# A change to a kernel

A Trainium2 kernel in raw Bass. Each change is traced through the code before it is run; then its result is given, and at the end why.

## The inputs

The reference program's inputs, by name, type and shape:

~~~text
x: float32 [3125, 256]
src: int32 [50000]
dst: int32 [50000]
L0_gnn_W1_l: float32 [256, 256]
L0_gnn_W1_r: float32 [256, 256]
L0_gnn_b1: float32 [256]
L0_gnn_W2_l: float32 [256, 256]
L0_gnn_W2_r: float32 [256, 256]
L0_gnn_b2: float32 [256]
L0_ffn_router_w: float32 [8, 256]
L0_ffn_w1: float32 [8, 256, 256]
L0_ffn_b1: float32 [8, 256]
L0_ffn_w2: float32 [8, 256, 256]
L0_ffn_b2: float32 [8, 256]
~~~

## The kernel

This version passes the check below. Parts that the changes do not touch are left out, as marked.

~~~python
from contextlib import ExitStack
import concourse.bass as bass
from concourse import mybir
F32 = mybir.dt.float32
F16 = mybir.dt.float16
I32 = mybir.dt.int32
U32 = mybir.dt.uint32
ALU = mybir.AluOpType
ACT = mybir.ActivationFunctionType
AX = mybir.AxisListType
RMAX = bass.bass_isa.ReduceOp.max
P = 128
EPS = 1e-5
EXPONENT_AT = 23
def build(nc, x, src, dst, w1l, w1r, b1, w2l, w2r, b2, router_w, ew1, eb1, ew2, eb2, out):
    N, D = x.shape
    E = src.shape[0]
    KD = D // P
    NT = -(-N // P)
    LAST = N - (NT - 1) * P
    WD = 4
    KEYS = NT * WD
    GW = 8
    HALF = 4
    TILE_GROUPS = P // (GW * WD)
    NW = -(-N // (GW * WD)) * GW
    NGROUP = NW // GW
    WPP = 112
    NG = NW // WPP
    PARTS = ((0, 4), (4, NG))
    RUN = 125
    FIRSTS = 4
    CHUNK = FIRSTS * RUN
    NCH = E // CHUNK
    ALL_COLS = 400
    ALL_ROWS = E // ALL_COLS
    AC = NT * P
    NE = router_w.shape[0]
    TOPK = 2
    BATCH = 4
    AHEAD = BATCH - 1
    NB = (NT + AHEAD) // BATCH
    RING8 = 2 * BATCH
    REGION = N + P + (-(N + P)) % 16
    MAX_TILES = (TOPK * N) // P + NE
    MIN_TILES = (TOPK * N) // P
    YS_TILES = MAX_TILES + 1
    SPARE = YS_TILES - MIN_TILES
    MIN_PAIRS = (TOPK * N) // P // 2
    NTAB = MAX_TILES + 6
# ... lines 51 to 53 left out
    with ExitStack() as ctx:
        def sb(name, shape, dt):
            return ctx.enter_context(nc.sbuf_tensor(name, shape, dt))
        def sem(name):
            return ctx.enter_context(nc.semaphore(name))
        bank = [ctx.enter_context(nc.psum_tensor(f"bank{i}", [P, 512], F32)) for i in range(4, 8)]
        counts_ps = ctx.enter_context(nc.psum_tensor("counts_ps", [P, 4, 512], F32))
        z1_dram = nc.dram_tensor("z1_dram", (NT * P, D), F32, kind="Internal").ap()
        z2_dram = nc.dram_tensor("z2_dram", (NT * P, D), F32, kind="Internal").ap()
        y2_dram = nc.dram_tensor("y2_dram", (NT * P, 2 * D), F16, kind="Internal").ap()
        u_dram = nc.dram_tensor("u_dram", (NT * P, D), F32, kind="Internal").ap()
        xs_dram = nc.dram_tensor("xs_dram", (NE * REGION, D), F32, kind="Internal").ap()
        ys_dram = nc.dram_tensor("ys_dram", ((YS_TILES + SPARE) * P, D), F32, kind="Internal").ap()
# ... lines 67 to 81 left out
        rows = sb("rows", [P, 4 * D], F32)
        xt, nrm, nrm_t, zi = (rows[:, k * D:(k + 1) * D] for k in range(4))
        zt = sb("zt", [P, D], F32)
        yo = sb("yo", [P, 2 * D], F16)
# ... lines 86 to 102 left out
        STEP = 4
        STEPS = ALL_COLS // STEP
# ... lines 105 to 109 left out
        def early(shape, dt, parts=P):
            n = 1 if dt is F16 else 2
            for d in shape:
                n *= d
            a = adj_flat[0:parts, used[0]:used[0] + n].bitcast(dt)
            used[0] += n + n % 2
            assert used[0] <= NT * AC - AC
            return a.rearrange("p (a b) -> p a b", b=shape[1]) if len(shape) == 2 else a
# ... lines 118 to 150 left out
        def later(shape, dt, flat=onehots, used=oh_used):
            n = 1
            for d in shape:
                n *= d
            a = flat[:, used[0]:used[0] + 2 * n].bitcast(dt)
            used[0] += 2 * n
            if len(shape) == 2:
                a = a.rearrange("p (a b) -> p a b", b=shape[1])
            if len(shape) == 3:
                a = a.rearrange("p (a b c) -> p a b c", b=shape[1], c=shape[2])
            return a
# ... lines 162 to 176 left out
        before = later([BATCH + 1, NE], F32)
# ... lines 178 to 189 left out
        FREE_TILES = 2 * KD * D // P
        ew1_sb, ew2_sb, eb_sb = (adj[:, n * NE:(n + 1) * NE, 0:2 * KD * D].bitcast(F32) for n in range(3))
        assert 3 * NE <= NT and KD == 2
        def ew(of, e, k):
            return of[:, bass.ds(e, 1), k * D:(k + 1) * D].rearrange("p a n -> p (a n)")
# ... lines 195 to 197 left out
        def expert(shape, dt):
            n = 2
            for d in shape:
                n *= d
            if moe_used[0] % AC == 0:
                moe_used[0] += 2 * KD * D
            if moe_used[0] // AC != (moe_used[0] + n - 1) // AC:
                moe_used[0] = (moe_used[0] // AC + 1) * AC + 2 * KD * D
            assert moe_used[0] % AC + n <= AC
            return later(shape, dt, adj_flat, moe_used)
        def expert_y(shape, dt):
            a = later(shape, dt, y_flat, y_used)
            assert y_used[0] <= NT * 2 * D
            return a
        xe = [expert([D], F32) for _ in range(2)]
        xe_t = [expert([D], F32) for _ in range(2)]
        hb = [expert([D], F32) for _ in range(2)]
        ge = [expert([D], F32) for _ in range(2)]
        ge_t = [expert([D], F32) for _ in range(2)]
        ye = [expert([D], F32) for _ in range(2)]
        zero_t = expert_y([D], F32)
        cnt = expert([NE], F32)
        end_i = expert([NE], I32)
        nt_i = expert([NE], I32)
        nt_f = expert([NE], F32)
        cum = [expert([NE], F32) for _ in range(4)]
        jump = expert([NE], F32)
        first_row = expert([NE], F32)
        iota_j = key_t[:, 0:2 * NTAB].bitcast(I32)
        jf = expert([NTAB], F32)
        tab_e = expert([NTAB], F32)
        tab_r = expert([NTAB], F32)
        past = expert([NTAB], F32)
        past_all = expert([NE - 1, NTAB], F32)
        stay_all = expert([NE - 1, NTAB], F32)
        stay = expert([NTAB], F32)
        tab_ei = expert([NTAB // 2], I32)
        tab_ef = expert([NTAB], F32)
        tab_ri = expert([NTAB], I32)
        npair_i = expert([2], I32)
        ends_i = expert([2], I32)
        slots_f = expert([NB * BATCH * TOPK], F32)
        moved = expert([NB * BATCH * TOPK], F32)
        slots_y = expert([NB * BATCH, TOPK], U32)
        place_f = [expert([NB * BATCH * TOPK], F32) for _ in range(2)]
        RING = 3
        assert (NT - 1) % RING == 0
        yg = expert_y([RING * TOPK, D], F32)
        ug = expert_y([RING, D], F32)
        og = expert_y([RING, D], F32)
        gix = expert([RING, TOPK], U32)
        names = ["edges_in", "x_in", "w_in", "consts", "iota", "first_ge", "firsts", "chunk_ix", "chunk_in", "start_ix",
                 "run_in", "keys", "keys_tr", "keys_in", "onehot", "counted", "adj_in", "wsq", "wnorm", "wsum", "wroot",
                 "scaled", "var_in", "rstd_in", "normed", "nrm_tr", "nrm_t_in", "projected", "hi_in", "yz_in", "z_out",
                 "agg", "z_in", "h_in", "y2_out", "zx_taken", "sums_free", "logits_in", "tok_free", "node_in", "pad_ok", "flag_in", "flag_all",
                 "tri_in", "rw_in", "u_ready", "u_out", "logits", "top", "expd", "masks", "prefix", "slots",
                 "flag_out", "all_in", "all_free", "all_keys", "all_onehot", "all_counted", "all_open", "all_window", "all_kept",
                 "all_done", "deg_eq", "deg_counted", "all_degrees", "held", "pool_held", "pool_step", "z1_in", "table", "ends", "padded", "ys_padded", "zeros", "ew_in", "xe_in", "xe_tr", "xe_t_in", "hid", "hb_in", "ge_in", "ge_tr",
                 "ge_t_in", "ye_ps", "ye_in", "ye_out", "gix_in", "yg_in", "ug_in", "og_in", "og_out"]
        S = {n: sem(n) for n in names}
        NQ = 5
        y2_in = [sem(f"y2_in{c}") for c in range(NQ)]
        chain = sem("dve_chain")
        chunk_in = [sem(f"chunk_in{q}") for q in range(2)]
        run_in = [sem(f"run_in{q}") for q in range(2)]
        scattered = [sem(f"scattered{q}") for q in range(2)]
        xe_in = [sem(f"xe_in{h}") for h in range(2)]
        ye_out = [sem(f"ye_out{h}") for h in range(2)]
        sum_out_of = [sem(f"sum_out{q}") for q in range(RING)]
        yg_in = [sem(f"yg_in{q}") for q in range(RING)]
        ug_in = [sem(f"ug_in{q}") for q in range(RING)]
        block = ctx.enter_context(nc.Block())
        runs_src = src[0:E].rearrange("(p c) -> p c", c=RUN)
        runs_dst = dst[0:E].rearrange("(p c) -> p c", c=RUN)
        chunks = dst.rearrange("(p c) -> p c", c=CHUNK)
        runs_of_dst = dst.rearrange("(p c) -> p c", c=RUN)
        def tile_rows(ap, t):
            return ap[bass.ds(t * P, P), :]
        def pad_experts(engine, of):
            engine.wait_ge(S["ends"], 1)
            engine.wait_ge(S["zeros"], 1)
            for e in of:
                end = engine.value_load(end_i[0:1, e:e + 1], min_val=e * REGION, max_val=e * REGION + N)
                engine.dma_start(xs_dram[bass.ds(end, P), :], zero_t).then_inc(S["padded"], 16)
        @block.sync
        def _(sp):
            sp.dma_start(dchunk, chunks).then_inc(S["edges_in"], 16)
            sp.dma_start(dnext[0:NCH - 1, 0:1], chunks[1:NCH, 0:1]).then_inc(S["edges_in"], 16)
            sp.dma_start(xt[:, :], x[0:P, :]).then_inc(S["x_in"], 16)
            for to, (l, r) in ((w, (w1l, w1r)), (w2_early, (w2l, w2r))):
                sp.dma_start(to[:, :, 0:D], l.rearrange("(k p) n -> p k n", p=P)).then_inc(S["w_in"], 16)
                sp.dma_start(to[:, :, D:2 * D], r.rearrange("(k p) n -> p k n", p=P)).then_inc(S["w_in"], 16)
            for b, v in ((b1b, b1), (b2b, b2)):
                sp.dma_start(b[:, :], v.rearrange("(a n) -> a n", a=1).to_broadcast((P, D))).then_inc(S["w_in"], 16)
            sp.wait_ge(S["normed"], 1)
            sp.dma_start(xt[:, :], x[P:2 * P, :]).then_inc(S["x_in"], 16)
            with sp.Fori(1, NT - 2) as t:
                sp.wait_ge(S["normed"], t + 1)
                sp.dma_start(xt[:, :], tile_rows(x, t + 1)).then_inc(S["x_in"], 16)
                sp.wait_ge(S["z1_in"], t)
                sp.dma_start(tile_rows(z1_dram, t - 1), zt[:, :]).then_inc(S["z_out"], 16)
            sp.wait_ge(S["pad_ok"], 1)
            sp.dma_start(xt[0:LAST, :], x[(NT - 1) * P:N, :]).then_inc(S["x_in"], 16)
            for t in range(NT - 3, NT):
                sp.wait_ge(S["z1_in"], t + 1)
                sp.dma_start(z1_dram[t * P:(t + 1) * P, :], zt[:, :]).then_inc(S["z_out"], 16)
            sp.wait_ge(S["flag_out"], 1)
            with sp.If(sp.value_load(flag_i[0:1, 0:1], min_val=0, max_val=1) == 1):
                sp.wait_ge(S["projected"], NT)
                sp.wait_ge(S["adj_in"], NGROUP)
                sp.dma_start(edge_i, dst.rearrange("(p c) -> p c", c=ALL_COLS)).then_inc(S["all_in"], 16)
                sp.wait_ge(S["all_free"], 1)
                sp.dma_start(edge_i, src.rearrange("(p c) -> p c", c=ALL_COLS)).then_inc(S["all_in"], 16)
                sp.wait_ge(S["all_done"], 1)
            sp.wait_ge(S["projected"], NT)
            sp.dma_start(w[:, :, 0:D], w2l.rearrange("(k p) n -> p k n", p=P)).then_inc(S["w_in"], 16)
            sp.dma_start(w[:, :, D:2 * D], w2r.rearrange("(k p) n -> p k n", p=P)).then_inc(S["w_in"], 16)
            sp.wait_ge(S["z_out"], 16 * NT)
            sp.dma_start(zi[:, :], z1_dram[0:P, :]).then_inc(S["z_in"], 16)
            with sp.Fori(0, NT - 1) as t:
                sp.wait_ge(S["h_in"], t + 1)
                sp.dma_start(zi[:, :], tile_rows(z1_dram, t + 1)).then_inc(S["z_in"], 16)
                sp.wait_ge(S["yz_in"], t + 1 + NT)
                sp.dma_start(tile_rows(z2_dram, t), zt[:, :]).then_inc(S["y2_out"], 16)
                sp.dma_start(tile_rows(y2_dram, t), yo[:, :]).then_inc(S["y2_out"], 16)
            sp.wait_ge(S["yz_in"], 2 * NT)
            sp.dma_start(z2_dram[(NT - 1) * P:, :], zt[:, :]).then_inc(S["y2_out"], 16)
            sp.dma_start(y2_dram[(NT - 1) * P:, :], yo[:, :]).then_inc(S["y2_out"], 16)
            sp.wait_ge(S["y2_out"], 32 * NT)
            y2v = y2_dram.rearrange("(t p) c -> p t c", p=P)
            for c in range(NQ):
                sp.dma_start(y[:, NT // NQ * c:NT // NQ * (c + 1), 0:2 * D], y2v[:, NT // NQ * c:NT // NQ * (c + 1), :]
                             ).then_inc(y2_in[c], 16)
                if c == 0:
                    sp.dma_start(zi[:, :], z2_dram[0:P, :]).then_inc(S["z_in"], 16)
                    sp.dma_start(xt[:, :], x[0:P, :]).then_inc(S["x_in"], 16)
            for k in range(KD):
                sp.dma_start(rw_t[:, k, :], router_w[:, k * P:(k + 1) * P].rearrange("e p -> p e")
                             ).then_inc(S["rw_in"], 16)
            def node_tile(t):
                sp.wait_ge(S["zx_taken"], t + 1)
                sp.dma_start(zi[:, :], tile_rows(z2_dram, t + 1)).then_inc(S["z_in"], 16)
                sp.dma_start(xt[:, :], tile_rows(x, t + 1)).then_inc(S["x_in"], 16)
                sp.wait_ge(S["u_ready"], t + 1)
                sp.dma_start(tile_rows(u_dram, t), uo).then_inc(S["u_out"], 16)
            with sp.Fori(0, FREE_TILES) as t:
                node_tile(t)
            with sp.Fori(0, NE) as e:
                node_tile(e + FREE_TILES)
                sp.wait_ge(S["agg"], NT + FREE_TILES)
                for to, w_e in ((ew1_sb, ew1), (ew2_sb, ew2)):
                    sp.dma_start(to[:, bass.ds(e, 1), :].rearrange("p a (k n) -> p (a k) n", n=D),
                                 w_e[bass.ds(e, 1), :, :].rearrange("a (k p) n -> p (a k) n", p=P)
                                 ).then_inc(S["ew_in"], 16)
                for n, b_e in enumerate((eb1, eb2)):
                    sp.dma_start(ew(eb_sb, e, n), b_e[bass.ds(e, 1), :].to_broadcast((P, D))).then_inc(S["ew_in"], 16)
            with sp.Fori(FREE_TILES + NE, NT - 2) as t:
                node_tile(t)
            sp.wait_ge(S["zx_taken"], NT - 1)
            sp.dma_start(zi[:, :], z2_dram[(NT - 1) * P:, :]).then_inc(S["z_in"], 16)
            sp.dma_start(xt[0:LAST, :], x[(NT - 1) * P:N, :]).then_inc(S["x_in"], 16)
            for t in range(NT - 2, NT):
                sp.wait_ge(S["u_ready"], t + 1)
                sp.dma_start(u_dram[t * P:(t + 1) * P, :], uo).then_inc(S["u_out"], 16)
            pad_experts(sp, range(0, NE // 2))
            sp.wait_ge(S["table"], 1)
            pairs = sp.value_load(npair_i[0:1, 0:1], min_val=MIN_PAIRS, max_val=(MAX_TILES + 1) // 2)
            def rows_of_pair(i):
                return [sp.value_load(tab_ri[0:1, bass.ds(i * 2 + h, 1)], min_val=0, max_val=NE * REGION - P)
                        for h in range(2)]
            def load_pair(i, rows_at=None):
                for h, row in enumerate(rows_at or rows_of_pair(i)):
                    sp.dma_start(xe[h], xs_dram[bass.ds(row, P), :]).then_inc(xe_in[h], 16)
            first_rows = rows_of_pair(0)
            sp.wait_ge(S["padded"], 16 * NE)
            for q in range(2):
                sp.wait_ge(scattered[q], 16 * TOPK * len(range(q, NT, 2)))
            load_pair(0, first_rows)
            end = sp.value_load(ends_i[0:1, 0:1], min_val=MIN_TILES * P, max_val=YS_TILES * P)
            sp.dma_start(ys_dram[bass.ds(end, SPARE * P), :].rearrange("(t p) n -> p t n", p=P),
                         zero_t.rearrange("p (a n) -> p a n", a=1).to_broadcast((P, SPARE, D))
                         ).then_inc(S["ys_padded"], 16)
            sp.wait_ge(S["xe_tr"], 1)
            load_pair(1)
            with sp.Fori(0, pairs) as i:
                sp.wait_ge(S["xe_tr"], i + 2)
                load_pair(i + 2)
            sp.wait_ge(S["u_out"], 16 * NT)
            for t in range(RING):
                sp.dma_start(ug[:, t, :], u_dram[t * P:(t + 1) * P, :]).then_inc(ug_in[t], 16)
            def sum_out(t, s, more=True):
                sp.wait_ge(S["og_in"], t + 1)
                sp.dma_start(tile_rows(out, t), og[:, s, :]).then_inc(sum_out_of[s], 16)
                if more:
                    sp.dma_start(ug[:, s, :], tile_rows(u_dram, t + RING)).then_inc(ug_in[s], 16)
            sum_out(0, 0)
            with sp.Fori(0, NT // RING - 1) as i:
                for q in range(RING):
                    sum_out(i * RING + (q + 1), (q + 1) % RING)
            for t in range(NT - RING, NT - 1):
                sum_out(t, t % RING, False)
            sp.wait_ge(S["og_in"], NT)
            sp.dma_start(out[(NT - 1) * P:N, :], og[0:LAST, (NT - 1) % RING, :]
                         ).then_inc(sum_out_of[(NT - 1) % RING], 16)
            for q in range(RING):
                sp.wait_ge(sum_out_of[q], 16 * len(range(q, NT, RING)))
        @block.gpsimd
        def _(pool):
            g = nc.gpsimd
            g.iota(wstart, [[WD, NW]], base=0, channel_multiplier=0).then_inc(S["iota"], 1)
            g.iota(wlo_i, [[WD * WPP, NG]], base=0, channel_multiplier=WD).then_inc(S["iota"], 1)
            g.iota(iota_4[:, :, :], [[1, P], [0, HALF]], base=1, channel_multiplier=0,
                   allow_small_or_imprecise_dtypes=True).then_inc(S["iota"], 1)
            pool.wait_ge(S["consts"], 1)
            g.affine_select(out=ident[:, :], in_=ident[:, :], compare_op=ALU.not_equal, fill=1.0, base=0,
                            pattern=[[-1, P]], channel_multiplier=1).then_inc(S["iota"], 1)
            pool.wait_ge(S["chunk_ix"], 1)
            for part, (lo, hi) in enumerate(PARTS):
                for k in range(lo, hi):
                    g.indirect_dma_start(crow[:, k, :], None, runs_of_dst,
                                         bass.IndirectOffsetOnAxis(ap=row_u[:, k:k + 1], axis=0)
                                         ).then_inc(chunk_in[part], 16)
            for part, (lo, hi) in enumerate(PARTS):
                pool.wait_ge(S["start_ix"], part + 1)
                for k in range(lo, hi):
                    for r, v in ((run_d, runs_dst), (run_s, runs_src)):
                        g.indirect_dma_start(r[:, k, :], None, v,
                                             bass.IndirectOffsetOnAxis(ap=start_u[:, k:k + 1], axis=1)
                                             ).then_inc(run_in[part], 16)
            with pool.Fori(0, NT) as t:
                pool.wait_ge(S["var_in"], t + 1)
                g.tensor_tensor(stat[:, 8:9], stat[:, 9:10], stat[:, 10:11], ALU.pow).then_inc(S["pool_step"], 1)
                pool.wait_ge(S["pool_step"], t + 1)
                g.tensor_tensor(stat[:, 13:14], stat[:, 8:9], stat[:, 12:13], ALU.mult).then_inc(S["rstd_in"], 1)
            pool.wait_ge(S["flag_in"], len(PARTS))
            g.partition_all_reduce(flag_all[:, :], flag[:, :], P, RMAX).then_inc(S["flag_all"], 1)
            pool.wait_ge(S["agg"], 1)
            g.iota(iota_ei, [[1, NE]], base=0, channel_multiplier=0).then_inc(S["iota"], 1)
            g.iota(iota_j, [[1, NTAB]], base=0, channel_multiplier=0).then_inc(S["iota"], 1)
            pool.wait_ge(S["tri_in"], 1)
            g.affine_select(out=node[:, NB * BATCH - 1:], in_=node[:, NB * BATCH - 1:], compare_op=ALU.is_ge, fill=0.0,
                            base=LAST - 1, pattern=[[0, 1]], channel_multiplier=-1).then_inc(S["iota"], 1)
            g.affine_select(out=tri, in_=tri, compare_op=ALU.is_gt, fill=0.0, base=0,
                            pattern=[[1, P]], channel_multiplier=-1).then_inc(S["iota"], 1)
            def root(t):
                pool.wait_ge(S["var_in"], t + NT + 1)
                g.tensor_tensor(stat[:, 8:9], stat[:, 9:10], stat[:, 10:11], ALU.pow).then_inc(S["rstd_in"], 1)
            def scatter(i, s, rows=P, first=False):
                pool.wait_ge(S["slots"], i * 2 + (s // BATCH + 1))
                pool.sem_inc(S["pool_held"], 1)
                for k in range(TOPK):
                    g.indirect_dma_start(xs_dram, bass.IndirectOffsetOnAxis(
                        ap=slot_u[s // BATCH][0:rows, s % BATCH * TOPK + k:s % BATCH * TOPK + k + 1], axis=0),
                        tok[(s + RING8 - AHEAD) % RING8][0:rows, :], None).then_inc(scattered[(s + 1) % 2], 16)
                if not first:
                    last = s % 2
                    pool.wait_ge(scattered[last], (i * BATCH + ((s - BATCH) // 2 + 1)) * (16 * TOPK))
                    pool.sem_inc(S["tok_free"], 1)
            def turn_of_tiles(i, first=False):
                for r in range(1, RING8 + 1):
                    root(i * RING8 + r)
                    for s in {1: (), RING8: (RING8 - 2, RING8 - 1)}.get(r, (r - 2,)):
                        if s >= AHEAD or not first:
                            scatter(i, s, first=first and s == AHEAD)
# ... lines 462 to 477 left out
            def gather(t, s):
                pool.wait_ge(S["gix_in"], t + 1)
                pool.sem_inc(S["pool_held"], 1)
                for k in range(TOPK):
                    g.indirect_dma_start(yg[:, s * TOPK + k, :], None, ys_rows,
                                         bass.IndirectOffsetOnAxis(ap=gix[:, s, k:k + 1], axis=0)
                                         ).then_inc(yg_in[s], 16)
# ... lines 485 to 488 left out
        def group_onehots(dve, group, slot):
            dve.wait_ge(S["counted"], group - 1)
            group_onehots_now(group, slot)
        def group_onehots_now(group, slot):
            for oh, n, of in ((oh_src, P, lo_t), (oh_key, KEYS, key_t)):
                last = nc.vector.tensor_tensor(
                    oh[0:RUN, slot, :].rearrange("p (g k w) -> p g k w", g=2, w=HALF),
                    iota_4[0:RUN, 0:n, :].rearrange("p (g k) w -> p g k w", g=1).to_broadcast((RUN, 2, n, HALF)),
                    of[0:RUN, bass.ds(group * GW, GW)].rearrange("p (g a w) -> p g a w", g=2, a=1
                                                                 ).to_broadcast((RUN, 2, n, HALF)), ALU.is_equal)
            last.then_inc(S["onehot"], 1)
        def group_counts(pe, group, slot):
            pe.wait_ge(S["onehot"], group + 1)
            for g in range(2):
                stat_g = oh_src[0:RUN, slot, g * HALF * P:(g + 1) * HALF * P].rearrange("p (k w) -> p k w", w=HALF)
                mov_g = oh_key[0:RUN, slot, g * HALF * KEYS:(g + 1) * HALF * KEYS].rearrange("p (k w) -> p k w", w=HALF)
                for h in range(HALF):
                    last = nc.tensor.matmul(counts_ps[:, 2 * slot + g, h * P:h * P + KEYS],
                                            stat_g[:, :, h:h + 1].rearrange("p k a -> p (k a)"),
                                            mov_g[:, :, h:h + 1].rearrange("p k a -> p (k a)"), start=True, stop=True)
            last.then_inc(S["counted"], 1)
        def group_keep(act, group, slot):
            act.wait_ge(S["counted"], group + 1)
            nc.scalar.activation(
                adj[:, :, bass.ds(group * GW * WD, GW * WD)].rearrange("p b (h d) -> p b h d", d=WD),
                counts_ps[:, 2 * slot:2 * slot + 2, :].rearrange("p g (w c) -> p (g w) c", w=HALF)[:, :, 0:KEYS]
                .rearrange("p h (b d) -> p b h d", d=WD),
                ACT.Copy).then_inc(S["adj_in"], 1)
        PER3 = 56
        @block.vector
        def _(dve):
# ... lines 520 to 522 left out
            def link(ins):
                count[0] += 1
                ins.then_inc(chain, 1)
                dve.wait_ge(chain, base[0] + count[0])
# ... lines 527 to 604 left out
            def stats(t):
                dve.wait_ge(S["x_in"], 16 * (t + 1))
                link(v.bn_stats(stat[:, 0:6], xt[:, :]))
                dve.sem_inc(S["held"], 1)
                link(v.bn_aggr(stat[:, 6:8], stat[:, 0:6]))
                v.tensor_scalar(stat[:, 12:13], stat[:, 6:7], -1.0, None, ALU.mult)
                v.tensor_scalar(stat[:, 9:10], stat[:, 7:8], EPS, None, ALU.add).then_inc(S["var_in"], 1)
            def split_y(t, out_, scale, bias=None):
                dve.wait_ge(S["hi_in"], t + 1)
                last = v.scalar_tensor_tensor(out_[0], bank[1][:, 0:D], scale, out_[1], ALU.mult, ALU.subtract)
                if bias is not None:
                    last = v.tensor_tensor(zt[:, :], bank[1][:, D:2 * D], bias, ALU.add)
                last.then_inc(S["yz_in"], 1)
            def yrow(t):
                return (y[:, bass.ds(t, 1), 0:D].rearrange("p a n -> p (a n)"),
                        y[:, bass.ds(t, 1), D:2 * D].rearrange("p a n -> p (a n)"))
# ... lines 621 to 624 left out
            def phase1(t, first=False, groups=TILE_GROUPS):
                stats(t)
                for q in range(groups):
                    group = t * TILE_GROUPS + q
                    if first and q < 2:
                        group_onehots_now(group, q % 2)
                    else:
                        group_onehots(dve, group, q % 2)
                    if q == min(2, groups - 1) and not first:
                        split_y(t - 1, yrow(t - 1), s1)
# ... lines 635 to 646 left out
            dve.wait_ge(S["nrm_tr"], NT - 1)
            link(v.memset(xt[:, :], 0.0))
            v.memset(stat[:, 11:12], 0.0).then_inc(S["pad_ok"], 1)
            phase1(NT - 1, groups=NGROUP - (NT - 1) * TILE_GROUPS)
# ... lines 651 to 657 left out
                def then(ins, at=0):
                    n[0] += 1
                    ins.then_inc(S["all_keys"], 1)
                    dve.wait_ge(S["all_keys"], at + n[0])
# ... lines 662 to 688 left out
                                col = (i * 2 + q) * STEP + c
                                v.tensor_scalar(all_src[:, q, c, :], all_iota,
                                                edge_lo[:, bass.ds(col, 1)], None, ALU.is_equal)
                                last = v.tensor_scalar(all_key[:, q, c, :], all_iota[:, 0:KEYS],
                                                       edge_key[:, bass.ds(col, 1)], None, ALU.is_equal)
                            last.then_inc(S["all_onehot"], 1)
                dve.wait_ge(S["all_degrees"], NT)
            dve.wait_ge(S["deg_counted"], 1)
            link(v.tensor_scalar(rdeg1[:, :], bank[2][:, 0:NT], 1.0, None, ALU.max))
            link(v.reciprocal(rdeg[:, :], rdeg1[:, :]))
            link(v.tensor_scalar(rdeg1[:, :], rdeg[:, :], i1, None, ALU.mult))
            def phase2(t, s):
                dve.wait_ge(S["z_in"], 16 * (t + 1))
                link(v.tensor_tensor(zi[:, :], zi[:, :], b1b[:, :], ALU.add))
                dve.wait_ge(S["agg"], t + 1)
                d = rdeg1[:, bass.ds(t, 1)]
                link(v.scalar_tensor_tensor(zi[:, :], counts_ps[:, s, 0:D], d, zi[:, :], ALU.mult, ALU.add))
                dve.wait_ge(S["nrm_tr"], t + NT)
                v.scalar_tensor_tensor(nrm[:, :], counts_ps[:, s, D:2 * D], d, zi[:, :], ALU.mult, ALU.add
                                       ).then_inc(S["h_in"], 1)
            def phase2_split(t, first=False):
                if first:
                    dve.wait_ge(S["z_out"], 16 * NT)
                else:
                    dve.wait_ge(S["y2_out"], 32 * t)
                split_y(t + NT, (yo[:, 0:D], yo[:, D:2 * D]), s2, b2b[:, :])
            phase2(0, 0)
            phase2(1, 1)
            phase2_split(0, True)
            phase2(2, 0)
            phase2_split(1)
            per = 4
            with dve.Fori(1, NT // 2) as i:
                start = count[0]
                base[0] = (i - 1) * per
                for q in range(2):
                    phase2(i * 2 + (q + 1), (q + 1) % 2)
                    phase2_split(i * 2 + q)
                assert count[0] - start == per
            base[0] = 0
            count[0] += per * (NT // 2 - 2)
            phase2_split(NT - 1)
            dve.wait_ge(S["counted"], NGROUP)
            dve.wait_ge(S["projected"], 2 * NT)
            v.memset(node[:, 0:AHEAD], 0.0)
            link(v.memset(node[:, AHEAD:], 1.0))
            v.memset(before[:, 0:1, :], 0.0)
            v.memset(tri, 1.0).then_inc(S["tri_in"], 1)
            dve.wait_ge(S["iota"], 8)
            link(v.tensor_copy(iota_e, iota_ei))
            link(v.tensor_scalar(base_e, iota_e, float(REGION), None, ALU.mult))
            link(v.tensor_scalar(rdeg[:, :], rdeg[:, :], i2, None, ALU.mult))
            dve.sem_inc(S["sums_free"], 1)
            def x2_and_norm(t, s, k, alone=False):
                dve.wait_ge(S["z_in"], 16 * (t + 1 + NT))
                dve.wait_ge(S["x_in"], 16 * (t + 1 + NT))
                if not alone:
                    dve.wait_ge(S["u_ready"], t)
                v.tensor_tensor(zt[:, :], zi[:, :], xt[:, :], ALU.add).then_inc(S["zx_taken"], 1)
                dve.wait_ge(S["zx_taken"], t + 1)
                dve.wait_ge(S["agg"], t + 1 + NT)
                d = rdeg[:, bass.ds(t, 1)]
                link(v.scalar_tensor_tensor(zt[:, :], counts_ps[:, s, 0:D], d, zt[:, :], ALU.mult, ALU.add))
                v.scalar_tensor_tensor(zt[:, :], counts_ps[:, s, D:2 * D], d, zt[:, :], ALU.mult, ALU.add
                                       ).then_inc(S["sums_free"], 1)
                dve.wait_ge(S["sums_free"], t + 2)
                link(v.bn_stats(stat[:, 0:6], zt[:, :]))
                dve.sem_inc(S["held"], 1)
                link(v.bn_aggr(stat[:, 6:8], stat[:, 0:6]))
                v.tensor_scalar(stat[:, 9:10], stat[:, 7:8], EPS, None, ALU.add).then_inc(S["var_in"], 1)
                dve.wait_ge(S["tok_free"], t + 1)
                dve.wait_ge(S["rstd_in"], t + 1 + NT)
                v.tensor_scalar(tok[k], zt[:, :], stat[:, 6:7], stat[:, 8:9], ALU.subtract, ALU.mult
                                ).then_inc(S["normed"], 1)
                dve.wait_ge(S["normed"], t + 1 + NT)
                if not alone:
                    dve.wait_ge(S["u_out"], t * 16)
                v.tensor_tensor(uo, zt[:, :], tok[k], ALU.add).then_inc(S["u_ready"], 1)
            def each(a, n):
                return a.rearrange("p (t a) -> p t a", a=1).to_broadcast((P, a.shape[1], n))
            def choose(j):
                dve.wait_ge(S["logits"], j * BATCH + 1)
                v.tensor_copy(lg, bank[1][:, 0:BATCH * NE].rearrange("p (t e) -> p t e", e=NE)
                              ).then_inc(S["logits_in"], 1)
                dve.wait_ge(S["logits_in"], j + 1)
                dve.sem_inc(S["held"], 1)
                for q in range(BATCH):
                    last = v.max(mx[:, q, :], lg[:, q, :])
                link(last)
                v.tensor_tensor(less, mx, mx[:, :, 0:1].to_broadcast((P, BATCH, NE)), ALU.subtract
                                ).then_inc(S["top"], 1)
                for q in range(BATCH):
                    last = v.max_index(mix[:, q, :], mx[:, q, :], lg[:, q, :])
                link(last)
                link(v.tensor_copy(pick, mix[:, :, 0:TOPK]))
                link(v.tensor_tensor(mask, iota_e.rearrange("p (a e) -> p a e", a=1).to_broadcast((P, BATCH * TOPK, NE)),
                                     each(pick.rearrange("p t k -> p (t k)"), NE), ALU.is_equal))
                by_rank = mask.rearrange("p (t k) e -> p t k e", k=TOPK)
                link(v.tensor_tensor(both, by_rank[:, :, 0, :], by_rank[:, :, 1, :], ALU.add))
                link(v.tensor_tensor(both, both, each(node[:, bass.ds(j * BATCH, BATCH)], NE), ALU.mult))
                v.tensor_copy(pairs_of[:, 0:1, :], both[:, 0:1, :])
                link(v.tensor_tensor(pairs_of[:, 1:, :], both[:, 1:, :], both[:, 0:BATCH - 1, :], ALU.add))
                v.tensor_copy(before[:, 1:3, :], pairs_of[:, 0:2, :])
                v.tensor_tensor(before[:, 3:5, :], pairs_of[:, 2:4, :], pairs_of[:, 0:2, :], ALU.add
                                ).then_inc(S["masks"], 1)
                dve.wait_ge(S["expd"], j + 1)
                link(v.tensor_reduce(esum, ex, AX.X, ALU.add))
                link(v.reciprocal(resum, esum))
                link(v.tensor_tensor(prob, ex[:, :, 0:TOPK], each(resum, TOPK), ALU.mult))
                link(v.tensor_reduce(esum, prob, AX.X, ALU.add))
                link(v.tensor_scalar(esum, esum, 1e-12, None, ALU.max))
                link(v.reciprocal(resum, esum))
                v.tensor_tensor(coef[:, bass.ds(j * BATCH, BATCH), :], prob, each(resum, TOPK), ALU.mult)
            def place(j, s):
                dve.wait_ge(S["prefix"], j + 1)
                link(v.tensor_tensor(pos, bank[3][:, 0:BATCH * NE].rearrange("p (t e) -> p t e", e=NE),
                                     base_e.rearrange("p (a e) -> p a e", a=1).to_broadcast((P, BATCH, NE)), ALU.add))
                v.tensor_tensor(base_e, base_e, bank[3][:, BATCH * NE:(BATCH + 1) * NE], ALU.add)
                for k in range(TOPK):
                    last = v.tensor_tensor(posm.rearrange("p (t k) e -> p t k e", k=TOPK)[:, :, k, :],
                                           mask.rearrange("p (t k) e -> p t k e", k=TOPK)[:, :, k, :], pos, ALU.mult)
                link(last)
                link(v.tensor_reduce(slot_f, posm, AX.X, ALU.add))
                v.tensor_copy(slots[:, bass.ds(j * BATCH * TOPK, BATCH * TOPK)], slot_f)
                v.tensor_copy(slot_u[s], slot_f).then_inc(S["slots"], 1)
            x2_and_norm(0, 0, 0, True)
            with dve.Fori(0, (NT - 1) // RING8) as i:
                start = count[0]
                base[0] = i * PER3
                for r in range(1, RING8 + 1):
                    x2_and_norm(i * RING8 + r, r % 2, r % RING8)
                    for half in range(2):
                        if r == half * BATCH + 1:
                            choose(i * 2 + half)
                        if r == half * BATCH + 2:
                            place(i * 2 + half, half)
                assert count[0] - start == PER3, count[0] - start
            base[0] = 0
            count[0] += PER3 * ((NT - 1) // RING8 - 1)
            choose(NB - 1)
            place(NB - 1, 0)
            dve.wait_ge(S["agg"], 2 * NT)
            v.memset(zero_t, 0.0).then_inc(S["zeros"], 1)
            v.tensor_copy(end_i, base_e).then_inc(S["ends"], 1)
            link(v.scalar_tensor_tensor(cnt, iota_e, -float(REGION), base_e, ALU.mult, ALU.add))
            link(v.tensor_scalar(nt_i, cnt, float(P - 1), None, ALU.add))
            link(v.tensor_scalar(nt_i, nt_i, P.bit_length() - 1, None, ALU.logical_shift_right))
            link(v.tensor_copy(cum[0], nt_i))
            for n, d in enumerate((1, 2, 4)):
                v.tensor_copy(cum[n + 1][:, 0:d], cum[n][:, 0:d])
                link(v.tensor_tensor(cum[n + 1][:, d:NE], cum[n][:, d:NE], cum[n][:, 0:NE - d], ALU.add))
            total = cum[3][:, NE - 1:NE]
            link(v.tensor_scalar(first_row[:, 1:NE], cum[3][:, 0:NE - 1], -float(P), None, ALU.mult))
            link(v.memset(first_row[:, 0:1], 0.0))
            link(v.scalar_tensor_tensor(first_row, iota_e, float(REGION), first_row, ALU.mult, ALU.add))
            link(v.tensor_tensor(jump[:, 0:NE - 1], first_row[:, 1:NE], first_row[:, 0:NE - 1], ALU.subtract))
            link(v.tensor_copy(jf, iota_j))
            shape = (P, NE - 1, NTAB)
            link(v.tensor_tensor(past_all, jf.rearrange("p (a j) -> p a j", a=1).to_broadcast(shape),
                                 cum[3][:, 0:NE - 1].rearrange("p (e a) -> p e a", a=1).to_broadcast(shape), ALU.is_ge))
            v.tensor_reduce(tab_e, past_all.rearrange("p e j -> p j e"), AX.X, ALU.add)
            link(v.tensor_tensor(stay_all, past_all,
                                 jump[:, 0:NE - 1].rearrange("p (e a) -> p e a", a=1).to_broadcast(shape), ALU.mult))
            link(v.tensor_reduce(stay, stay_all.rearrange("p e j -> p j e"), AX.X, ALU.add))
            link(v.scalar_tensor_tensor(tab_r, jf, float(P), stay, ALU.mult, ALU.add))
            link(v.tensor_scalar(stay, jf, total, None, ALU.is_lt))
            v.tensor_scalar(past, jf, total, None, ALU.is_ge)
            link(v.tensor_copy(cnt[:, 0:1], tab_e[:, 0:1]))
            link(v.tensor_copy(cnt[:, 1:2], tab_r[:, 0:1]))
            v.tensor_tensor(tab_e, tab_e, stay, ALU.mult)
            link(v.tensor_tensor(tab_r, tab_r, stay, ALU.mult))
            link(v.scalar_tensor_tensor(tab_ef, past, cnt[:, 0:1], tab_e, ALU.mult, ALU.add))
            of_pair = tab_ef.rearrange("p (i h) -> p i h", h=2)
            v.scalar_tensor_tensor(tab_ei, of_pair[:, :, 1:2].rearrange("p i h -> p (i h)"), float(NE),
                                   of_pair[:, :, 0:1].rearrange("p i h -> p (i h)"), ALU.mult, ALU.add)
            link(v.scalar_tensor_tensor(tab_ri, past, cnt[:, 1:2], tab_r, ALU.mult, ALU.add))
            v.tensor_scalar(ends_i[:, 0:1], total, float(P), None, ALU.mult)
            link(v.tensor_scalar(npair_i[:, 1:2], total, 1.0, None, ALU.add))
            v.tensor_scalar(npair_i[:, 0:1], npair_i[:, 1:2], 1, None, ALU.logical_shift_right).then_inc(S["table"], 1)
            link(v.tensor_copy(slots_f, slots))
            for e in range(1, NE):
                link(v.tensor_scalar(moved, slots_f, float(e * REGION), jump[:, e - 1:e], ALU.is_ge, ALU.mult))
                if e == 1:
                    kept = slots_f
                link(v.tensor_tensor(place_f[e % 2], kept, moved, ALU.subtract))
                kept = place_f[e % 2]
            v.tensor_copy(slots_y.rearrange("p t k -> p (t k)"), kept)
            dve.wait_ge(S["ew_in"], 16 * 4 * NE)
            dve.wait_ge(S["table"], 1)
            pairs = dve.value_load(npair_i[0:1, 0:1], min_val=MIN_PAIRS, max_val=(MAX_TILES + 1) // 2)
            def experts_of(i):
                both_of = dve.value_load(tab_ei[0:1, bass.ds(i, 1)], min_val=0, max_val=NE * NE - 1)
                return both_of % NE, both_of // NE
            def hidden(i, es):
                for h in range(2):
                    dve.wait_ge(S["hid"], i * 2 + h + 1)
                    v.tensor_tensor(hb[h], counts_ps[:, 2 + h, 0:D], ew(eb_sb, es[h], 0), ALU.add
                                    ).then_inc(S["hb_in"], 1)
            def result(i, es, first=False):
                for h in range(2):
                    dve.wait_ge(S["ye_ps"], i * 2 + h + 1)
                    if not first:
                        dve.wait_ge(ye_out[h], i * 16)
                    v.tensor_tensor(ye[h], bank[2 + h][:, 0:D], ew(eb_sb, es[h], 1), ALU.add).then_inc(S["ye_in"], 1)
            dve.sem_inc(S["ye_in"], 2)
            hidden(0, experts_of(0))
            hidden(1, experts_of(1))
            result(0, experts_of(0), True)
            with dve.Fori(1, pairs) as i:
                hidden(i + 1, experts_of(i + 1))
                result(i, experts_of(i))
            def indices(t, s):
                link(v.tensor_copy(gix[:, s, :], slots_y[:, bass.ds(t + AHEAD, 1), :].rearrange("p a k -> p (a k)")))
                v.memset(stat[:, 14:15], 0.0).then_inc(S["gix_in"], 1)
            def combine(t, s, turn, more=True, first=False):
                dve.wait_ge(yg_in[s], turn * (16 * TOPK) + 16 * TOPK)
                dve.wait_ge(ug_in[s], turn * 16 + 16)
                if not first:
                    dve.wait_ge(sum_out_of[s], turn * 16)
                for k in range(TOPK):
                    ins = v.scalar_tensor_tensor(og[:, s, :], yg[:, s * TOPK + k, :],
                                                 coef[:, bass.ds(t + AHEAD, 1), k:k + 1].rearrange("p a k -> p (a k)"),
                                                 ug[:, s, :] if k == 0 else og[:, s, :], ALU.mult, ALU.add)
                    if k == 0:
                        link(ins)
                ins.then_inc(S["og_in"], 1)
                if more:
                    indices(t + RING, s)
            for t in range(RING):
                indices(t, t)
            for t in range(RING):
                combine(t, t, 0, True, True)
            combine(RING, 0, 1)
            with dve.Fori(1, NT // RING - 1) as i:
                start = count[0]
                base[0] = (i - 1) * (2 * RING)
                for q in range(RING):
                    combine(i * RING + (q + 1), (q + 1) % RING, i + (q + 1) // RING)
                assert count[0] - start == 2 * RING
            base[0] = 0
            count[0] += 2 * RING * (NT // RING - 3)
            for t in range(NT - RING, NT):
                combine(t, t % RING, t // RING, False)
        @block.tensor
        def _(pe):
            te = nc.tensor
            pe.wait_ge(S["consts"], 2)
            pe.wait_ge(S["first_ge"], 1)
            for k in range(NG):
                for j in range(FIRSTS):
                    last = te.matmul(bank[2][0:WPP, k:k + 1], below[:, j, k * WPP:(k + 1) * WPP], one_h[0:NCH, :],
# ... lines 940 to 961 left out
            def transposes(t):
                for k in range(KD):
                    last = te.transpose(bank[0][:, k * P:(k + 1) * P], nrm[:, k * P:(k + 1) * P], ident[:, :])
                last.then_inc(S["nrm_tr"], 1)
            def project_half(t, k, first=False, layer1=False):
                if k == 0:
                    pe.wait_ge(S["nrm_t_in"], t + 1)
                    if not first:
                        pe.wait_ge(S["yz_in"], t)
                        if layer1:
                            pe.wait_ge(S["z1_in"], t)
                last = te.matmul(bank[1][:, :], nrm_t[:, k * P:(k + 1) * P], w[:, k, :],
                                 start=(k == 0), stop=(k == KD - 1))
                if k == KD - 1:
                    last.then_inc(S["projected"], 1)
            def project(t, layer1=False):
                for k in range(KD):
                    project_half(t, k, False, layer1)
            def counts(group, slot, fresh):
                if fresh:
                    pe.wait_ge(S["scaled"], 1)
                else:
                    pe.wait_ge(S["adj_in"], group - 1)
                group_counts(pe, group, slot)
            def phase1(t, first=False, groups=TILE_GROUPS):
                for q in range(groups):
                    counts(t * TILE_GROUPS + q, q % 2, first and q < 2)
                    if q == 1:
                        pe.wait_ge(S["normed"], t + 1)
                        if not first:
                            pe.wait_ge(S["nrm_t_in"], t)
                        transposes(t)
                    if q >= 2:
                        project_half(t, q - 2, first, True)
                if groups == 2:
                    project(t, True)
# ... lines 998 to 1001 left out
            def aggregate(t, s, mid=None, at=NT // 3, mid2=None, ready=None):
                for b in range(NT):
                    if ready is not None:
                        ready(b)
                    if mid is not None and b == at:
                        mid()
                    if mid2 is not None and b == NT - 2:
                        mid2()
                    last = te.matmul(counts_ps[:, s, :], adj[:, b, bass.ds(t * P, P)], y[:, b, :],
                                     start=(b == 0), stop=(b == NT - 1))
                last.then_inc(S["agg"], 1)
            def phase2(t, s, fresh=False, first=False):
                if not fresh:
                    pe.wait_ge(S["h_in"], t - 1)
                def mid():
                    pe.wait_ge(S["h_in"], t)
                    pe.wait_ge(S["nrm_t_in"], t + NT - 1)
                    transposes(t + NT - 1)
                aggregate(t, s, None if first else mid)
                if not first:
                    project(t + NT - 1)
# ... lines 1023 to 1052 left out
            with pe.Fori(1, NT // 2) as i:
                for q in range(2):
                    phase2(i * 2 + (q + 1), (q + 1) % 2)
            pe.wait_ge(S["h_in"], NT)
            pe.wait_ge(S["nrm_t_in"], 2 * NT - 1)
            transposes(2 * NT - 1)
# ... lines 1059 to 1075 left out
            def prefix(j):
                pe.wait_ge(S["masks"], j + 1)
                te.matmul(bank[3][:, 0:BATCH * NE], tri, both.rearrange("p t e -> p (t e)"), start=True, stop=False)
                te.matmul(bank[3][:, 0:BATCH * NE], ones[:, :], before[:, 0:BATCH, :].rearrange("p t e -> p (t e)"),
                          start=False, stop=True)
                te.matmul(bank[3][:, BATCH * NE:(BATCH + 1) * NE], ones[:, :],
                          before[:, BATCH:, :].rearrange("p t e -> p (t e)"), start=True, stop=True
                          ).then_inc(S["prefix"], 1)
            def first_reads(b):
                if b % (NT // NQ) == 0:
                    pe.wait_ge(y2_in[b // (NT // NQ)], 16)
            aggregate(0, 0, ready=first_reads)
            pe.wait_ge(S["rw_in"], 16 * KD)
# ... lines 1089 to 1101 left out
            def turn_rows(i):
                for h in range(2):
                    pe.wait_ge(xe_in[h], i * 16 + 16)
                    for k in range(KD):
                        last = te.transpose(counts_ps[:, h, k * P:(k + 1) * P], xe[h][:, k * P:(k + 1) * P], ident[:, :])
                last.then_inc(S["xe_tr"], 1)
# ... lines 1108 to 1111 left out
            def experts_of(i):
                both_of = pe.value_load(tab_ei[0:1, bass.ds(i, 1)], min_val=0, max_val=NE * NE - 1)
                return both_of % NE, both_of // NE
            def hidden(i, es):
                for h in range(2):
                    pe.wait_ge(S["xe_t_in"], i * 2 + h + 1)
                    for k in range(KD):
                        last = te.matmul(counts_ps[:, 2 + h, 0:D], xe_t[h][:, k * P:(k + 1) * P], ew(ew1_sb, es[h], k),
                                         start=(k == 0), stop=(k == KD - 1))
                    last.then_inc(S["hid"], 1)
            def turn_hidden(i):
                for h in range(2):
                    pe.wait_ge(S["ge_in"], i * 2 + h + 1)
                    for k in range(KD):
                        last = te.transpose(bank[h][:, k * P:(k + 1) * P], ge[h][:, k * P:(k + 1) * P], ident[:, :])
                    last.then_inc(S["ge_tr"], 1)
            def result(i, es):
                for h in range(2):
                    pe.wait_ge(S["ge_t_in"], i * 2 + h + 1)
                    pe.wait_ge(S["ye_in"], i * 2 + h + 1)
                    for k in range(KD):
                        last = te.matmul(bank[2 + h][:, 0:D], ge_t[h][:, k * P:(k + 1) * P], ew(ew2_sb, es[h], k),
                                         start=(k == 0), stop=(k == KD - 1))
                    last.then_inc(S["ye_ps"], 1)
# ... lines 1136 to 1146 left out
        def _(act):
# ... lines 1148 to 1152 left out
            def turn(t, func):
                act.wait_ge(S["nrm_tr"], t + 1)
                act.wait_ge(S["projected"], t)
                a.activation(nrm_t[:, :], bank[0][:, 0:D], func).then_inc(S["nrm_t_in"], 1)
            def high(t, to, scale):
                act.wait_ge(S["projected"], t + 1)
                a.activation(to, bank[1][:, 0:D], ACT.Copy, scale=scale).then_inc(S["hi_in"], 1)
            def phase1(t, first=False, groups=TILE_GROUPS):
                for q in range(groups):
                    if q == 0:
                        act.wait_ge(S["rstd_in"], t + 1)
                        if not first:
                            act.wait_ge(S["nrm_tr"], t)
                        a.activation(nrm[:, :], xt[:, :], ACT.Identity, bias=stat[:, 13:14], scale=stat[:, 8:9]
                                     ).then_inc(S["normed"], 1)
                    group_keep(act, t * TILE_GROUPS + q, q % 2)
# ... lines 1169 to 1195 left out
            def phase2(t, first=False):
                turn(t + NT, ACT.Relu)
                if not first:
                    act.wait_ge(S["y2_out"], 32 * t)
                high(t + NT, yo[:, D:2 * D], scl_i[:, 9:10].bitcast(F32))
            phase2(0, True)
            with act.Fori(1, NT) as t:
                phase2(t)
            def phase3(t):
                act.wait_ge(S["nrm_tr"], t + 1 + 2 * NT)
                a.activation(nrm_t[:, :], bank[0][:, 0:D], ACT.Copy).then_inc(S["nrm_t_in"], 1)
            def powers(j):
                act.wait_ge(S["top"], j + 1)
                a.activation(ex, less, ACT.Exp).then_inc(S["expd"], 1)
# ... lines 1210 to 1220 left out
            def turn_rows():
                for h in range(2):
                    a.activation(xe_t[h], counts_ps[:, h, 0:D], ACT.Copy).then_inc(S["xe_t_in"], 1)
            a.activation(scl[:, 14:15], scl[:, 8:9], ACT.Gelu)
            def gelu(i):
                for h in range(2):
                    act.wait_ge(S["hb_in"], i * 2 + h + 1)
                    a.activation(ge[h], hb[h], ACT.Gelu).then_inc(S["ge_in"], 1)
# ... lines 1229 to 1240 left out
_INS = ["x", "src", "dst", "L0_gnn_W1_l", "L0_gnn_W1_r", "L0_gnn_b1", "L0_gnn_W2_l", "L0_gnn_W2_r", "L0_gnn_b2",
        "L0_ffn_router_w", "L0_ffn_w1", "L0_ffn_b1", "L0_ffn_w2", "L0_ffn_b2"]
def kernel(**inputs):
# ... lines 1244 to 1249 left out
    for name in _INS:
        a = _np.ascontiguousarray(inputs[name])
        arrays[f"in_{name}"] = a
        args.append(nc.dram_tensor(f"in_{name}", a.shape, _mybir.dt.from_np(a.dtype), kind="ExternalInput").ap())
    out = nc.dram_tensor("out_0", arrays["in_x"].shape, F32, kind="ExternalOutput").ap()
# ... lines 1255 to 1259 left out
~~~

## The check

Each version is built for the chip and then run in the instruction-level simulator with its race detector on. The run must end, and the outputs must be finite and agree with the reference within bounds. A version can fail by a data race, a semaphore race, a deadlock, NaN or inf, wrong values, a read of memory that it has not written, or a refusal by the build. The simulator fills memory that was never written with NaN and refuses most reads of bytes that still belong to an earlier tile.

## Change 1, to the kernel above

~~~diff
--- before.py
+++ after.py
@@ -320,17 +320,22 @@
                 sp.wait_ge(S["yz_in"], t + 1 + NT)
                 sp.dma_start(tile_rows(z2_dram, t), zt[:, :]).then_inc(S["y2_out"], 16)
                 sp.dma_start(tile_rows(y2_dram, t), yo[:, :]).then_inc(S["y2_out"], 16)
+            y2v = y2_dram.rearrange("(t p) c -> p t c", p=P)
+            def y2_chunk(c):
+                sp.dma_start(y[:, NT // NQ * c:NT // NQ * (c + 1), 0:2 * D], y2v[:, NT // NQ * c:NT // NQ * (c + 1), :]
+                             ).then_inc(y2_in[c], 16)
+            sp.wait_ge(S["y2_out"], 32 * (NT - 1))
+            sp.wait_ge(S["agg"], NT)
+            for c in range(NQ - 1):
+                y2_chunk(c)
+            sp.wait_ge(S["h_in"], NT)
+            sp.dma_start(zi[:, :], z2_dram[0:P, :]).then_inc(S["z_in"], 16)
+            sp.dma_start(xt[:, :], x[0:P, :]).then_inc(S["x_in"], 16)
             sp.wait_ge(S["yz_in"], 2 * NT)
             sp.dma_start(z2_dram[(NT - 1) * P:, :], zt[:, :]).then_inc(S["y2_out"], 16)
             sp.dma_start(y2_dram[(NT - 1) * P:, :], yo[:, :]).then_inc(S["y2_out"], 16)
             sp.wait_ge(S["y2_out"], 32 * NT)
-            y2v = y2_dram.rearrange("(t p) c -> p t c", p=P)
-            for c in range(NQ):
-                sp.dma_start(y[:, NT // NQ * c:NT // NQ * (c + 1), 0:2 * D], y2v[:, NT // NQ * c:NT // NQ * (c + 1), :]
-                             ).then_inc(y2_in[c], 16)
-                if c == 0:
-                    sp.dma_start(zi[:, :], z2_dram[0:P, :]).then_inc(S["z_in"], 16)
-                    sp.dma_start(xt[:, :], x[0:P, :]).then_inc(S["x_in"], 16)
+            y2_chunk(NQ - 1)
             for k in range(KD):
                 sp.dma_start(rw_t[:, k, :], router_w[:, k * P:(k + 1) * P].rearrange("e p -> p e")
                              ).then_inc(S["rw_in"], 16)
@@ -811,6 +816,7 @@
                 link(v.tensor_reduce(slot_f, posm, AX.X, ALU.add))
                 v.tensor_copy(slots[:, bass.ds(j * BATCH * TOPK, BATCH * TOPK)], slot_f)
                 v.tensor_copy(slot_u[s], slot_f).then_inc(S["slots"], 1)
+            dve.wait_ge(S["y2_out"], 32 * NT)
             x2_and_norm(0, 0, 0, True)
             with dve.Fori(0, (NT - 1) // RING8) as i:
                 start = count[0]
~~~

### Trace

1. The diff has three hunks of effect.
 - In `sync`, `y2v` and a helper `y2_chunk(c)` now stand before the last tile's stores. After waits on `y2_out` ≥ 32*(NT-1) and `agg` ≥ NT, chunks 0..NQ-2 load `y2_dram` into `y` (`y2_in[c]`).
 - After `h_in` ≥ NT, the loads of `zi` (from `z2_dram` tile 0) and `xt` (from `x` tile 0) follow, on `z_in` and `x_in`. The last stores of `zt` and `yo` come after these, then `y2_chunk(NQ - 1)`.
 - In `vector`, `dve.wait_ge(S["y2_out"], 32 * NT)` stands before `x2_and_norm(0, 0, 0, True)`.

2. Sizes. `(NT - 1) % RING == 0`, turns of 8 over NT-1 tiles and five chunks of `NT // NQ` fit NT = 25. NG = NW/112 fits too: NW = 784 gives NG = 7, 98 windows of 32 nodes, 25 tiles. With NT = 25 each chunk is 5 tiles: chunks 0..3 are tiles 0..19, and chunk 4 is tiles 20..24.

3. Are the DRAM rows of chunks 0..3 written before they are read? The Fori runs t = 0..23 and issues two stores per trip, 16 each on `y2_out`, so 32*24 = 768 is the full total of tiles 0..23. The last tile's stores are issued only later in the same SP stream, so nothing else can fill the count to 768. The Trainium skill's DMA page says that only the full count means the data has landed; here it is the full count of every DMA issued so far on that semaphore. Tiles 0..19 and z2 tile 0 are therefore in DRAM. The later store to tile 24 touches rows 3072 and up, disjoint from chunks 0..3.

4. Is `y` free when chunks 0..3 overwrite it? Its last layer 1 readers are `te.matmul(..., adj..., y[:, b, :])` in `aggregate`, with `last.then_inc(S["agg"], 1)`. Matmuls complete in program order (TensorE page), so `agg` ≥ 25 covers all 25 aggregates of layer 1. The writers of `y` were DVE's splits and ACT's `high` in phase 1; those aggregates read what they wrote. The 26th aggregate is `aggregate(0, 0, ready=first_reads)`, which waits for `y2_in[0]` at b = 0, so it cannot push `agg` to 25 early or read old rows. Its b = 5, 10, 15, 20 wait for `y2_in[1..4]`. Chunk 4 is loaded later, and b = 20 waits for exactly that chunk. Each `y2_in[c]` has a single increment of 16. Closed.

5. The old order let `y2_in[0]` imply `yz_in` ≥ 2*NT and with it everything DVE had done. Does PE now start layer 2 while DVE still reads `counts_ps[:, 0, :]`? The last layer 1 tile is t = 24, from i = 11, q = 1: slot (1+1)%2 = 0, the very slot that `aggregate(0, 0)` overwrites. DVE reads it in `phase2(24, 0)`, and its last read carries `h_in` = 25. PE's own stream has, after its Fori, `pe.wait_ge(S["h_in"], NT)` before `transposes(2 * NT - 1)`, and `aggregate(0, 0)` is later in that stream. So slot 0 is released by a wait on PE itself, not through `y2_in[0]`. Tile 23's slot 1 was read earlier by the same DVE stream.

6. Other banks. The aggregate writes only `counts_ps`; the last projection goes to `bank[1]`, which DVE reads in `phase2_split(24)`. Lines 1059 to 1075 and 1089 to 1101 are left out, so the logits' writer of `bank[1]` is not seen. The printed layer 2 normalised rows (`tok`) are written in DVE's stream after `phase2_split(24)`, so work on those rows is behind that read.

7. Is `zi` free at `h_in` ≥ 25? `phase2(24)` reads and writes `zi`, with its last read in the op that carries `h_in`. The two ops that write `zi` before it are waited for by `link`. So the load follows the last reader. It also follows the wait `z_in` ≥ 16*25 in `phase2(24)`, so the new increment takes the count from 400 to 416 after that wait was met. `x2_and_norm(0)` waits for 16*26 = 416. The next load of `zi` waits for `zx_taken` ≥ 1. No two increments compete.

8. Is `xt` free? Its last users in phase 1 are `bn_stats` on DVE and the normalising activation on ACT of tile 24 (`normed`). Layer 2 of the GNN rests on those rows: `h_in` ≥ 25 lies downstream of all aggregates, hence of all projections of phase 1. `x_in` was 16*25 = 400; the new load makes 416, and `x2_and_norm(0)` waits for 416. The earlier time adds no reader, since `phase2` uses `zi` and `nrm`, not `xt`.

9. What was lost with the old order for `zt` and `yo`? Formerly `z_in` = 416 implied `y2_out` = 32*25, so the store out of `zt` had ended before `v.tensor_tensor(zt[:, :], zi[:, :], xt[:, :], ALU.add)` overwrote it. Now the load of `zi` is issued before that store. Does DVE overwrite `zt` in flight? The new `dve.wait_ge(S["y2_out"], 32 * NT)` needs 800, the full total of all 50 stores, and stands just ahead of the first write. The DVE work between `phase2_split(24)` and it writes `node`, `before`, `tri`, `iota_e`, `base_e` and `rdeg`; those were not held by `y2_out` before either. `tok` and `uo` are also written only after the wait.

10. Deadlock, by hand at the end. DVE's order is `phase2(24)`, `phase2_split(23)`, then after the loop `phase2_split(24)`. SP's trip t = 23 waits for `yz_in` ≥ 49, which `phase2_split(23)` gives. That op follows `phase2(24)`, so `agg` = 25 and `h_in` = 25 are already met when SP reaches its new waits. The wait for 768 depends on issued DMAs alone. `phase2_split(24)` and ACT's `high(49)` need `y2_out` ≥ 768: issued. PE's last projection needs `yz_in` ≥ 49 and ACT's turn. Then `yz_in` = 50 lets SP store tile 24, reach 800 and release DVE. DVE's new wait stands after `phase2_split(24)`, the op SP needs, so no cycle forms.

11. Could 800 be met early on DVE? Only 50 increments of 16 exist on `y2_out`, so 800 needs every one. The router load `rw_in` keeps its place behind the same wait for 32*NT.

12. Operands and names: `y2v` is defined before `y2_chunk` uses it, the helper's access patterns equal the old ones, and the DMAs stay on SP. The added wait is no chained op, so `count` and the PER3 assertion do not move; it also stands outside the Fori.

13. Weighing. No fault was found. The riskiest access is the layer 2 matmul into `counts_ps[:, 0, :]`; `pe.wait_ge(S["h_in"], NT)` closes it. The second is `zt` under its last store, closed by the added DVE wait. The remaining doubt is in omitted lines that could lean on the old meaning of `y2_in[0]` or put another tenant in `y` or `xt`. The forecast is that the version passes.

Verdict before the run: it passes the check (chance of passing: 90 in 100).

### Result

The version passed the check.

## Why change 1 passed

A near version failed with a data race:

~~~text
RaceCondition: Single-core race (core 0)
WRITE(zt) without proper synchronization with prior op READ(zt) that updates y2_out to 784, but this WRITE only waited on y2_out >= 768. The prior op is SDMA packets on HWDGE queue of SP (qSPDynamicHW) engines 0,1,2,3,4,5,6,7,8,9,10,11,12,13,14,15 (#139 on engine 0).
Prior Instruction I-165 :  SP DMACopy wait:S[yz_in]>=50 out=[dt.float32@z2_dram_set+786432:[[256, 128], [1, 256]]] in=[dt.float32@zt_set:[[256, 128], [1, 256]]] queue=qSPDynamicHW mode=Copy oob_is_err=True cce_op=AluOpType.bypass single_packet=False ant_dge_precooked=True  update:S[y2_out]+=16
[cut]
~~~

From that version to this one:

~~~diff
--- before.py
+++ after.py
@@ -817,4 +817,5 @@
                 v.tensor_copy(slots[:, bass.ds(j * BATCH * TOPK, BATCH * TOPK)], slot_f)
                 v.tensor_copy(slot_u[s], slot_f).then_inc(S["slots"], 1)
+            dve.wait_ge(S["y2_out"], 32 * NT)
             x2_and_norm(0, 0, 0, True)
             with dve.Fori(0, (NT - 1) // RING8) as i:
~~~

The change moves the loads of `zi` and `xt` for the first layer 2 tile ahead of the last store out of `zt`. Before it, SP issued them only after `sp.wait_ge(S["y2_out"], 32 * NT)`, so DVE's wait on `z_in` in `x2_and_norm(0, 0, 0, True)` also meant that the `zt` store had ended. That implied order is gone.

The added `dve.wait_ge(S["y2_out"], 32 * NT)` restores it: NT = 25, so it needs 800, which takes all 50 stores of 16.

The near version lacks only this line. DVE's last `y2_out` wait there is `32 * t` = 768 in `phase2_split(24)`. The message names I-165, the store from `zt` to `z2_dram` at 786432 (24*128*256 elements), which raises `y2_out` to 784. The part shown does not print the writing instruction; likely it is `v.tensor_tensor(zt[:, :], zi[:, :], xt[:, :], ALU.add)`. The rule comes from the message: a write into a store's source buffer needs proper synchronization with the store's read, for instance by a wait that covers its count or by one on something issued behind such a wait. The Trainium skill's DMA page adds that only the full count means the data has landed.

The other early accesses hold: `agg` ≥ 25 frees `y`, SP's `h_in` ≥ 25 frees `zi` and `xt`, and PE's own `pe.wait_ge(S["h_in"], NT)` frees `counts_ps` slot 0.

The trace in hindsight. The forecast was right. Step 9 decided it: it found the lost order on `zt` and closed it with the added wait at 800, the line whose absence makes the near version race. Step 5 also holds: tile 24 uses slot 0, and PE waits for its last reader. The trace's 768 stands in the message, and its 800 is one store of 16 past the message's 784.

Step 1 is false in "three hunks of effect": the diff has two hunks. Step 2 misnames its 98: that is `NGROUP`, groups of GW * WD = 32 nodes, while NW = 784 counts the windows of WD = 4 nodes; NT = 25 stands.

Step 6 leaves the logits' writer of `bank[1]` to left-out lines, and step 13 leaves other tenants of `y` and `xt` open. The pass settles these for the simulator's check only, on the paths that this run executed with these inputs; a run on the chip is not run. No second fault was named.

To carry over. When a load is moved ahead of a store whose completion it used to imply, check that every later writer of the store's source buffer is still properly synchronized with the store's read, for instance by a wait that covers that store's full count or by one on something issued behind such a wait.
